# A change to a kernel

A Trainium2 kernel in raw Bass. Each change is traced through the code before it is run; then its result is given, and at the end why.

## The inputs

From the reference program:

~~~python
kernel_name = 'mk_vit_tower_d2_tok_img4096_r4_0674cf'
~~~

The reference program's inputs, by name, type and shape:

~~~text
x: float32 [16, 128, 64, 2]
L0_tok_log_dt: float32 [128]
L0_tok_B: float32 [128, 64, 2]
L0_tok_inv_A_real: float32 [128, 64]
L0_tok_A_imag: float32 [128, 64]
L0_attn_Wq: float32 [1024, 1024]
L0_attn_Wk: float32 [1024, 256]
L0_attn_Wv: float32 [1024, 256]
L0_attn_Wo: float32 [1024, 1024]
L0_ffn_route_w: float32 [8, 1024]
L0_ffn_A: float32 [8, 16, 1024]
L0_ffn_Bw: float32 [8, 1024, 16]
L1_ffn_W_base: float32 [1024, 1024]
L1_ffn_b_base: float32 [1024]
L1_ffn_enc0: float32 [32, 1024]
L1_ffn_enc1: float32 [8, 1024]
L1_ffn_coefs0: float32 [3, 1024, 32]
L1_ffn_coefs1: float32 [3, 1024, 8]
L1_ffn_mask0: bool [3, 1024, 32]
L1_ffn_mask1: bool [3, 1024, 8]
~~~

## The kernel

This version passes the check below. Parts that the changes do not touch are left out, as marked.

~~~python
import math
from contextlib import ExitStack
import numpy as np
import concourse.bass as bass
from concourse import mybir
DEBUG = None
FLAG_FROM = 0.0
F32 = mybir.dt.float32
BF16 = mybir.dt.bfloat16
F32R = mybir.dt.float32r
U32 = mybir.dt.uint32
U8 = mybir.dt.uint8
# ... lines 13 to 15 left out
P = 128
C, T, N = 16, 128, 64
L = 1024
KC = L // P
HEADS, KV, DH = 32, 8, 32
GRP = HEADS // KV
NQKV = L + 2 * KV * DH
# ... lines 23 to 28 left out
LB = 128
LA = L // LB
HC = 8
NCH = T // HC
def s4d_phase(nc, d, cst, s4d_out, qbuf, wload):
    ctx = ExitStack()
    with ctx:
        sb = lambda name, shape, dt=F32: ctx.enter_context(nc.sbuf_tensor(name, shape, dt))
        sem = lambda name: ctx.enter_context(nc.semaphore(name))
# ... lines 38 to 40 left out
        xT = sb("xT", [P, T, C])
# ... lines 42 to 63 left out
        ps = ctx.enter_context(nc.psum_tensor("ps", [P, 8, 512], F32))
# ... lines 65 to 71 left out
        with nc.Block() as block:
# ... lines 73 to 97 left out
            def _(dve):
# ... lines 99 to 168 left out
                def turns(i):
# ... lines 170 to 177 left out
                    V.tensor_tensor(chunk, chunk, rnd[:, :], ALU.subtract).then_inc(s_a1, 1)
# ... lines 179 to 183 left out
                def mix(i):
                    for par in range(2):
# ... lines 186 to 193 left out
                        V.tensor_tensor(Qd[:, par, :, :], Q[:, bass.ds(q_at(k), HC), :], Ed[:, par, :, :], ALU.mult).then_inc(s_qd, 1)
# ... lines 195 to 215 left out
            def _(pe):
                pe.wait_ge(d_cst, 16 * len(cst))
# ... lines 218 to 253 left out
            def _(act):
                A = nc.scalar.activation
                act.wait_ge(d_par, 64)
                A(dt[:, :], logdt[:, :], ACT.Exp)
                A(Ar[:, :], invA[:, :], ACT.Exp).then_inc(s_exp1, 1)
# ... lines 259 to 261 left out
                A(dec[:, :, :], dec[:, :, :], ACT.Exp).then_inc(s_exp2, 1)
# ... lines 263 to 265 left out
                A(ang[:, :, :, :], ang[:, :, :, :], ACT.Sin, scale=TWO_PI).then_inc(s_sin, 1)
                bank = [0]
                def ev(dst, nb):
                    act.wait_ge(s_tr, bank[0] + 1)
                    A(dst, ps[:, bank[0] % 8, 0:nb * P].rearrange("p (k t) -> p k t", t=P), ACT.Copy).then_inc(s_ev, 1)
# ... lines 271 to 278 left out
                with act.Fori(0, NCH) as i:
                    act.wait_ge(s_turn, i + 1)
                    chunk = Q[:, bass.ds(q_at(i), HC), :]
                    A(chunk, chunk, ACT.Sin, scale=TWO_PI).then_inc(s_qs, 1)
# ... lines 283 to 290 left out
                def stage(i):
                    for par in range(2):
                        if not (isinstance(i, int) and i == 0):
                            act.wait_ge(d_st[par], 16 * i)
                        for q in range(HC // 4):
                            act.wait_ge(s_mm, 4 * i + 2 * par + q + 1)
                            A(ST[:, par, q * 512:(q + 1) * 512], ps[:, par * 2 + q, :], ACT.Copy).then_inc(s_st, 1)
# ... lines 298 to 308 left out
def attention_phase(nc, d, cst, s4d_out, HO, wraw, d_w):
    ctx = ExitStack()
    with ctx:
        sb = lambda name, shape, dt=F32: ctx.enter_context(nc.sbuf_tensor(name, shape, dt))
        sem = lambda name: ctx.enter_context(nc.semaphore(name))
        ident, nhalf, eps = cst["ident"], cst["nhalf"], cst["eps"]
        h3 = HO[:, :].rearrange("p (c l) -> p c l", l=L)
# ... lines 316 to 319 left out
        whi = sb("whi", [P, KC, NQKV], F32R); wlo = sb("wlo", [P, KC, NQKV], F32R)
        xn = sb("xn", [P, L]); xhi = sb("xhi", [P, KC, T], F32R); xlo = sb("xlo", [P, KC, T], F32R)
# ... lines 322 to 327 left out
        ps = ctx.enter_context(nc.psum_tensor("ps1", [P, 8, 512], F32))
        B_R, B_Q, B_S, B_PT, B_PV = 0, 2, 4, 6, 7
        KVD = KV * DH
        FREE = C - KC * NQKV // L
        d_c = sem("d_c"); d_h = sem("d_h")
        s_ln = sem("s_ln"); s_mv = sem("s_mv"); s_rs = sem("s_rs"); s_xn = sem("s_xn"); s_zero = sem("s_zero")
        s_tr = sem("s_tr1"); s_rev = sem("s_rev"); s_qkv = sem("s_qkv"); s_rp = sem("s_rp"); s_qk = sem("s_qk"); s_vn = sem("s_vn"); s_v = sem("s_v")
        s_tx = sem("s_tx"); s_txe = sem("s_txe"); s_xlo = sem("s_xlo")
        s_whi = sem("s_whi"); s_wlo = [sem("s_wlo0"), sem("s_wlo1")]
        s_sc = sem("s_sc"); s_mx = sem("s_mx"); s_nmx = sem("s_nmx"); s_exp = sem("s_exp"); s_rc = sem("s_rc"); s_pn = sem("s_pn"); s_pt = sem("s_pt")
        s_pte = sem("s_pte"); s_pv = sem("s_pv"); s_pve = sem("s_pve")
        def wait(eng, s, i, per, extra):
            if late_enough(i, per, extra):
                eng.wait_ge(s, count(i, per, extra))
        with nc.Block() as block:
            @block.sync
            def _(sp):
                for t, name in ((mask, "mask"), (identb, "identb"), (cosr, "cosr"), (sinr, "sinr")):
                    sp.dma_start(t[:, :], d[name]).then_inc(d_c, 16)
                def load(c):
                    sp.dma_start(h3[:, bass.ds(c, 1), :].rearrange("p o (a b) -> p (o a) b", b=LB),
                                 s4d_out[bass.ds(c, 1), :, :, :].rearrange("o a t b -> t (o a) b")).then_inc(d_h, 16)
                load(0)
                with sp.Fori(1, FREE) as c:
                    sp.wait_ge(d_h, c * 16)
                    load(c)
                for j in range(2):
                    sp.wait_ge(s_wlo[j], 3)
                with sp.Fori(FREE, C) as c:
                    sp.wait_ge(d_h, c * 16)
                    load(c)
                sp.wait_ge(d_h, C * 16)
            def low_parts(eng, ops, j):
                for m in range(3):
                    k, n = slice(4 * j, 4 * j + 4), slice(m * 512, m * 512 + 512)
                    eng.wait_ge(s_whi, 2 * m + j + 1)
                    ops.tensor_tensor(wlo[:, k, n], wraw[:, k, n], whi[:, k, n].bitcast(F32), ALU.subtract).then_inc(s_wlo[j], 1)
# ... lines 365 to 384 left out
                def body(i, ahead):
                    rope(i, 0)
                    if ahead:
                        norm(i + 1)
                    rope(i, 1)
                    rope(i, 2)
# ... lines 391 to 397 left out
            def _(dve):
                V = nc.vector
                dve.wait_ge(d_c, 64)
                def stats(i):
                    dve.wait_ge(d_h, (i + 1) * 16)
                    V.bn_stats(st[:, 0, :], h3[:, bass.ds(i, 1), 0:512])
                    V.bn_stats(st[:, 1, :], h3[:, bass.ds(i, 1), 512:1024]).then_inc(s_ln, 1)
# ... lines 405 to 407 left out
                def normalise(i):
                    dve.wait_ge(s_rs, i * 2 + 2)
                    wait(dve, s_tx, i, 2, 0)
                    V.tensor_scalar(xn[:, :], h3[:, bass.ds(i, 1), :], mv[:, 0:1], rs[:, 0:1], ALU.subtract, ALU.mult).then_inc(s_xn, 1)
                def rope(i, m):
# ... lines 413 to 415 left out
                    src = ps[:, B_Q + m % 2, 0:w].rearrange("p (h e) -> p h e", e=DH)
# ... lines 417 to 422 left out
                    for half in range(2):
                        other = slice((1 - half) * 16, (1 - half) * 16 + 16)
                        own = slice(half * 16, half * 16 + 16)
# ... lines 426 to 428 left out
                def low_x(i):
                    wait(dve, s_qkv, i, 3, 0)
                    for half in range(2):
                        dve.wait_ge(s_txe, i * 2 + half + 1)
                        w = slice(4 * half, 4 * half + 4)
                        V.tensor_tensor(xlo[:, w, :].rearrange("p k t -> p (k t)"), ps[:, B_R + half, :],
                                        xhi[:, w, :].rearrange("p k t -> p (k t)").bitcast(F32), ALU.subtract).then_inc(s_xlo, 1)
# ... lines 436 to 439 left out
                def maxima(i, g):
                    dve.wait_ge(s_sc, i * NG + g + 1)
                    V.tensor_reduce(mx[:, g % 2, :], ps[:, B_S + g % 2, :].rearrange("p (h k) -> p h k", k=T), AX.X, ALU.max).then_inc(s_mx, 1)
# ... lines 443 to 451 left out
                def body(i, first, second, ahead):
                    for s in range(NG + 2):
                        if second and 1 <= s <= NG:
                            probabilities(i - 1, s - 1)
                        if second and s < NG:
                            maxima(i - 1, s)
                        if first and s == NG + 1:
                            rope(i, 2)
                        if first and s == 2:
                            rope(i, 0)
                        if ahead and s == 4:
                            stats(i + 1)
                        if ahead and s == 5:
                            normalise(i + 1)
                        if first and s == 6:
                            rope(i, 1)
                    if ahead:
                        low_x(i + 1)
                    if first:
                        values(i)
# ... lines 472 to 482 left out
            def _(pe):
                M = nc.tensor.matmul
# ... lines 485 to 506 left out
                def project(i, steps, split):
                    for step in steps:
# ... lines 509 to 517 left out
                        if split and k % 4 == 0:
                            pe.wait_ge(s_wlo[k // 4], m + 1)
# ... lines 520 to 525 left out
                def scores(i, g):
# ... lines 527 to 531 left out
                    M(out, qT[:, g // 4, g % 4, :], kT[:, g // 4, :, :].rearrange("p j t -> p (j t)"), start=False, stop=True).then_inc(s_sc, 1)
# ... lines 533 to 538 left out
                def values(i, g):
# ... lines 540 to 543 left out
                    M(ps[:, B_PV, :], Vt[:, (g // 4) * P:(g // 4 + 1) * P], pT[:, g % 2, :], start=True, stop=True).then_inc(s_pv, 1)
                STEPS = [0, 4, 8, 10, 12, 14, 16, 18, 20, 24, 24]
                def body(i, first, second, ahead):
                    for s in range(NG + 2):
                        if second and s >= 2:
                            probsT(i - 1, s - 2)
                        if second and s < NG and s > 0:
                            scores(i - 1, s)
                        if first:
                            project(i, range(STEPS[s], STEPS[s + 1]), not second)
                        if second and s == 0:
                            scores(i - 1, 0)
                        if first and s == NG + 1:
                            transpose_qk(i, 1, ahead)
                        if second and s >= 2:
                            values(i - 1, s - 2)
                        if first and s == NG:
                            transpose_qk(i, 0, ahead)
                    if ahead:
                        transpose_x(i + 1, False)
                    if first:
                        transpose_qk(i, 2, ahead)
                pe.wait_ge(d_c, 64)
# ... lines 567 to 569 left out
                with pe.Fori(2, C - 1) as i:
# ... lines 571 to 574 left out
            def _(act):
                A = nc.scalar.activation
                def evict_x(i):
                    wait(act, s_qkv, i, 3, 0)
                    for half in range(2):
                        act.wait_ge(s_tx, i * 2 + half + 1)
                        A(xhi[:, 4 * half:4 * half + 4, :].rearrange("p k t -> p (k t)"), ps[:, B_R + half, :], ACT.Copy).then_inc(s_txe, 1)
                def high_parts():
                    act.wait_ge(d_w, 48)
                    for m in range(3):
                        for j in range(2):
                            k, n = slice(4 * j, 4 * j + 4), slice(m * 512, m * 512 + 512)
                            A(whi[:, k, n], wraw[:, k, n], ACT.Copy).then_inc(s_whi, 1)
                def evict_qk(i, m):
                    act.wait_ge(s_tr, i * 3 + m + 1)
                    if m == 0:
                        wait(act, s_sc, i, NG, 0)
                        for jj in range(4):
                            rows = slice(32 * jj, 32 * jj + 32)
                            A(kT[rows, :, jj, :], ps[rows, B_R, 0:2 * T].rearrange("p (j t) -> p j t", t=T), ACT.Copy).then_inc(s_rev, 1)
                    else:
                        A(qT[:, m - 1, :, :].rearrange("p g t -> p (g t)"), ps[:, B_R + m % 2, :], ACT.Copy).then_inc(s_rev, 1)
                def exps(i, g):
                    act.wait_ge(s_nmx, i * NG + g + 1)
                    wait(act, s_pt, i, NG, g - 1)
                    for j in range(4):
                        last = A(pr[:, g % 2, j, :], ps[:, B_S + g % 2, j * T:(j + 1) * T], ACT.Exp, bias=mx[:, g % 2, j:j + 1], scale=SCALE,
                                 accum_out=rsum[:, g % 2, j:j + 1])
                    last.then_inc(s_exp, 1)
                def evict_pT(i, g):
                    act.wait_ge(s_pt, i * NG + g + 1)
                    wait(act, s_pv, i, NG, g - 1)
                    A(pT[:, g % 2, :], ps[:, B_PT, :], ACT.Copy).then_inc(s_pte, 1)
                def outputs(i, g):
                    act.wait_ge(s_pv, i * NG + g + 1)
                    for jj in range(4):
                        rows = slice(32 * jj, 32 * jj + 32)
                        last = A(h3[rows, bass.ds(i, 1), g * T:(g + 1) * T], ps[rows, B_PV, jj * T:(jj + 1) * T], ACT.Copy)
                    last.then_inc(s_pve, 1)
                def body(i, first, second, ahead):
                    for s in range(NG + 2):
                        if second and s >= 2:
                            evict_pT(i - 1, s - 2)
                        if first and s == NG + 1:
                            evict_qk(i, 0)
                        if second and s >= 3:
                            outputs(i - 1, s - 3)
                        if second and s < NG:
                            exps(i - 1, s)
                        if first and s == NG + 1:
                            evict_qk(i, 1)
                    if second:
                        outputs(i - 1, NG - 1)
                    if ahead:
                        evict_x(i + 1)
                    if first:
                        evict_qk(i, 2)
                act.wait_ge(s_zero, 1)
                high_parts()
                evict_x(0)
                body(0, True, False, True)
                body(1, True, True, True)
                with act.Fori(2, C - 1) as i:
# ... lines 638 to 644 stand in the diff
        sem = lambda name: ctx.enter_context(nc.semaphore(name))
        ident, eps, nhalf = cst["ident"], cst["eps"], cst["nhalf"]
        h3 = HO[:, :].rearrange("p (c l) -> p c l", l=L)
# ... lines 648 to 661 stand in the diff
        def wait(eng, s, i, per, extra):
            if late_enough(i, per, extra):
                eng.wait_ge(s, count(i, per, extra))
# ... lines 665 to 679 stand in the diff
                load(0)
                with sp.Fori(1, C) as c:
# ... lines 682 to 693 stand in the diff
                    pool.wait_ge(s_mv, i + 1)
                    nc.gpsimd.tensor_tensor(ve[:, :], mv[:, 1:2], eps[:, :], ALU.add).then_inc(s_rs, 1)
                    pool.wait_ge(s_rs, i * 2 + 1)
                    nc.gpsimd.tensor_tensor(rs[:, :], ve[:, :], nhalf[:, :], ALU.pow).then_inc(s_rs, 1)
                with pool.Fori(0, C - 1) as i:
                    body(i, True)
                body(C - 1, False)
# ... lines 701 to 706 stand in the diff
                    if half == 0:
                        dve.wait_ge(d_h, i * 16 + 16)
                    dve.wait_ge(s_wo, i * 2 + half + 1)
                    if half == 0:
                        dve.wait_ge(s_oc, i + 1)
                    V.tensor_tensor(h3[:, bass.ds(i, 1), w], ps[:, B_O + half, :], h0[:, w], ALU.add).then_inc(s_res, 1)
                def stats(i):
                    dve.wait_ge(s_res, i * 2 + 2)
                    V.tensor_copy(nop[:, 1:2], eps[:, :])
                    for half in range(2):
                        last = V.bn_stats(st[:, half, :], h3[:, bass.ds(i, 1), half * 512:half * 512 + 512])
# ... lines 718 to 721 left out
                def normalise(i):
                    dve.wait_ge(s_rs, i * 2 + 2)
                    wait(dve, s_tn, i, 2, 0)
                    V.tensor_scalar(xn[:, :], h3[:, bass.ds(i, 1), :], mv[:, 0:1], rs[:, 0:1], ALU.subtract, ALU.mult).then_inc(s_xn, 1)
# ... lines 726 to 733 left out
                    V.tensor_copy(atf[:, :], at[:, 0:1]).then_inc(s_top, 1)
                    dve.wait_ge(s_top, i * 4 + 3)
                    V.tensor_scalar(rw[:, :], iota8[:, :], atf[:, 0:1], top[:, 0:1], ALU.is_equal, ALU.mult).then_inc(s_top, 1)
                    dve.wait_ge(s_top, i * 4 + 4)
                    V.tensor_tensor(wh[:, :, :], ra[:, E:EA].rearrange("p (e r) -> p e r", r=R),
                                    rw[:, :].unsqueeze(2).to_broadcast([P, E, R]), ALU.mult).then_inc(s_wh, 1)
                def finish(i):
                    for half in range(2):
                        w = slice(half * 512, half * 512 + 512)
                        dve.wait_ge(s_up, i * 2 + half + 1)
# ... lines 744 to 759 stand in the diff
                body(C, False, True)
            @block.tensor
            def _(pe):
                M = nc.tensor.matmul
                pe.wait_ge(d_c, 16 * (3 + KC))
                for k in range(KC):
                    nc.tensor.transpose(ps[:, k, 0:E], route[:, k * P:(k + 1) * P], ident[0:E, 0:E])
                    nc.tensor.transpose(ps[:, k, E:EA], down[:, k * P:(k + 1) * P], ident[:, :]).then_inc(s_str, 1)
                for k in range(KC):
                    pe.wait_ge(s_sev, k + 1)
                    nc.tensor.transpose(ps[:, k, 0:P], upr[:, k, :, :].rearrange("p e r -> p (e r)"), ident[:, :]).then_inc(s_str, 1)
                pe.wait_ge(s_sev, 2 * KC)
                def transposes(done, bank, src, half):
# ... lines 773 to 787 stand in the diff
                            wait(pe, s_out, i, 2, half - 3)
                            transposes(s_tn, B_TN, xn, half)
                        pe.wait_ge(s_tne, i * 2)
                        wait(pe, s_rae, i, 1, -1)
                        for k in range(KC):
# ... lines 793 to 806 stand in the diff
                body(0, True, False)
                body(1, True, True)
                with pe.Fori(2, C) as i:
                    body(i, True, True)
                body(C, False, True)
# ... lines 812 to 824 stand in the diff
                            act.wait_ge(s_tn, (i - 1) * 2 + half + 1)
                            A(xT[:, 4 * half:4 * half + 4, :].rearrange("p k t -> p (k t)"), ps[:, B_TN + half, :], ACT.Copy).then_inc(s_tne, 1)
                        act.wait_ge(s_ra, i)
                        wait(act, s_wh, i, 1, -1)
                        A(ra[:, :], ps[:, B_RA, 0:EA], ACT.Copy).then_inc(s_rae, 1)
# ... lines 830 to 839 stand in the diff
TOP = int(math.log(L))
NV = 4
def correlation_phase(nc, d, cst, HO, vals, idxs, means, rstds):
    ctx = ExitStack()
    with ctx:
        sb = lambda name, shape, dt=F32: ctx.enter_context(nc.sbuf_tensor(name, shape, dt))
        sem = lambda name: ctx.enter_context(nc.semaphore(name))
        ident, eps, nhalf = cst["ident"], cst["eps"], cst["nhalf"]
        h3 = HO[:, :].rearrange("p (c l) -> p c l", l=L)
        fwd = sb("fwd", [P, 4, 2, K2])
        signs = sb("signs", [1, K2]); nyq = sb("nyq", [P, 2, 1])
        invE = sb("invE", [P, 2, K2 + 1]); invX = sb("invX", [1, K2 + 1]); invO = sb("invO", [P, 2, K2])
        y = sb("y", [P, L]); ev = sb("ev", [P, K1 + 1]); od = sb("od", [P, K1 + 1]); fold = sb("fold", [P, 2, 4, K2])
        foldT = sb("foldT", [P, 8, TG * T])
        sqr = sb("sqr", [P, 2, TG * T]); sqi = sb("sqi", [P, 4, TG * T]); power = sb("power", [P, 4, TG * T])
# ... lines 855 to 857 left out
        ps = ctx.enter_context(nc.psum_tensor("ps4", [P, 8, 512], F32))
        B_T, B_F, B_E, B_O = 0, 2, 6, 7
        d_c = sem("d_c4")
        s_ln = sem("s_ln4"); s_mv = sem("s_mv4"); s_rs = sem("s_rs4"); s_y = sem("s_y4"); s_keep = sem("s_keep"); s_ev = sem("s_ev4")
        s_fe = sem("s_fe"); s_od = sem("s_od"); s_fo = sem("s_fo"); s_t = sem("s_t4"); s_te = sem("s_te4"); s_f = sem("s_f4"); s_sq = sem("s_sq")
        s_pw = sem("s_pw"); s_inv = sem("s_inv"); s_even = sem("s_even"); s_corr = sem("s_corr"); s_mid = sem("s_mid"); s_max = sem("s_max"); s_idx = sem("s_idx")
        s_kv = sem("s_kv")
        def wait(eng, s, i, per, extra):
            if late_enough(i, per, extra):
                eng.wait_ge(s, count(i, per, extra))
        back = lambda t, hi, n: t[:, hi:hi - n:-1]
        with nc.Block() as block:
            @block.sync
            def _(sp):
                for t, name in ((fwd, "fwd"), (signs, "signs"), (nyq, "nyq"), (invE, "invE"), (invX, "invX"), (invO, "invO")):
                    sp.dma_start(t[tuple([slice(None)] * len(t.shape))], d[name]).then_inc(d_c, 16)
            @block.gpsimd
            def _(pool):
                G = nc.gpsimd
                def norm(t):
# ... lines 878 to 882 left out
                    G.tensor_copy(rstds[:, bass.ds(t, 1)], rs[:, :])
                    G.tensor_copy(means[:, bass.ds(t, 1)], mv[:, 0:1]).then_inc(s_keep, 1)
                def odd(t, k):
                    pool.wait_ge(s_y, t + 1)
                    wait(pool, s_fo, t, 3, 0)
                    G.tensor_tensor(od[:, 1:K1], y[:, 1:K1], back(y, L - 1, K1 - 1), ALU.subtract).then_inc(s_od, 1)
                    pool.wait_ge(s_od, t + 1)
                    wait(pool, s_t, t, 2, -2)
                    G.tensor_tensor(fold[:, k % 2, 1, 1:K2], od[:, 1:K2], back(od, K1 - 1, K2 - 1), ALU.subtract).then_inc(s_fo, 1)
# ... lines 892 to 899 left out
                def keep(t, k):
                    pool.wait_ge(s_idx, t + 1)
                    G.tensor_copy(vals[:, bass.ds(t, 1), :], vt[:, k % 2, :])
                    G.tensor_copy(idxs[:, bass.ds(t, 1), :], it[:, k % 2, :]).then_inc(s_kv, 1)
                def body(g, first, second):
                    for k in range(TG):
                        if first:
                            norm(g * TG + k)
                            odd(g * TG + k, k)
                        if second and k >= 1:
                            keep((g - 1) * TG + k - 1, k - 1)
                    if second:
                        keep((g - 1) * TG + TG - 1, TG - 1)
                    if first:
                        powers(g)
                body(0, True, False)
                body(1, True, True)
                with pool.Fori(2, C // TG) as g:
# ... lines 918 to 920 left out
            def _(dve):
                V = nc.vector
                def fold_tile(t, k):
# ... lines 924 to 933 left out
                    V.tensor_scalar(y[:, :], h3[:, bass.ds(t, 1), :], mv[:, 0:1], rs[:, 0:1], ALU.subtract, ALU.mult).then_inc(s_y, 1)
# ... lines 935 to 956 left out
                def body(g, first, second):
                    for k in range(TG):
                        if first:
                            fold_tile(g * TG + k, k)
                        if second and k >= 1:
                            largest((g - 1) * TG + k - 1, k - 1)
                    if second:
                        largest((g - 1) * TG + TG - 1, TG - 1)
# ... lines 965 to 970 left out
            def _(pe):
                M = nc.tensor.matmul
# ... lines 973 to 981 left out
                def forward(g):
                    pe.wait_ge(s_te, (g + 1) * 2 * TG)
                    for j in range(4):
                        odd, mc = divmod(j, 2)
                        cols = slice(mc * P, (mc + 1) * P)
                        for part in range(2):
                            wait(pe, s_sq, g, 8, 2 * j + part - 3)
                            out = ps[:, B_F + 2 * (j % 2) + part, :]
                            src = 2 * odd + part
# ... lines 991 to 998 left out
                def inverse(t, k):
# ... lines 1000 to 1003 left out
                    M(ps[:, B_E, 0:K2 + 1], sqi[0:1, 0, rows], invX[0:1, :], start=False, stop=True).then_inc(s_inv, 1)
# ... lines 1005 to 1008 left out
                pe.wait_ge(d_c, 96)
                def body(g, first, second):
                    for k in range(TG):
                        if first:
                            transposes(g * TG + k, k)
                        if second:
                            if k == 0:
                                pe.wait_ge(s_pw, g * 4)
                            inverse((g - 1) * TG + k, k)
                    if first:
                        forward(g)
# ... lines 1020 to 1025 left out
            def _(act):
                A = nc.scalar.activation
                def body(g, first, second):
                    for k in range(TG):
                        if first:
                            t = g * TG + k
                            if k == 0:
                                wait(act, s_f, g, 8, 0)
                            for half in range(2):
                                act.wait_ge(s_t, t * 2 + half + 1)
                                A(foldT[:, 4 * half:4 * half + 4, k * T:(k + 1) * T], ps[:, B_T + half, :].rearrange("p (q t) -> p q t", t=T),
                                  ACT.Copy).then_inc(s_te, 1)
                        if second:
                            u = (g - 1) * TG + k
                            act.wait_ge(s_inv, u * 2 + 1)
                            wait(act, s_corr, u, 1, 0)
                            A(even[:, :], ps[:, B_E, 0:K2 + 1], ACT.Copy).then_inc(s_even, 1)
                    if first:
                        for j in range(4):
                            for part in range(2):
                                act.wait_ge(s_f, g * 8 + 2 * j + part + 1)
                                if part == 0:
                                    wait(act, s_pw, g, 4, j - 1)
                                elif j == 0:
                                    wait(act, s_inv, g, 2 * TG, 0)
                                dst = sqi[:, j, :] if part else sqr[:, j % 2, :]
                                A(dst, ps[:, B_F + 2 * (j % 2) + part, :], ACT.Square).then_inc(s_sq, 1)
# ... lines 1053 to 1057 left out
def shift_phase(nc, d, cst, HO, vals, idxs, means, rstds, scale, shift):
    ctx = ExitStack()
    with ctx:
        sb = lambda name, shape, dt=F32: ctx.enter_context(nc.sbuf_tensor(name, shape, dt))
        sem = lambda name: ctx.enter_context(nc.semaphore(name))
        ident = cst["ident"]
        h3 = HO[:, :].rearrange("p (c l) -> p c l", l=L)
# ... lines 1065 to 1070 left out
        ps = ctx.enter_context(nc.psum_tensor("ps5", [P, 512], F32))
        s = sem("s_chain5"); s_d = sem("s_diff"); s_e = sem("s_exp5"); s_f = sem("s_flag"); s_ft = sem("s_flagT"); s_r = sem("s_roll")
        with nc.Block() as block:
# ... lines 1074 to 1082 left out
            def _(dve):
# ... lines 1084 to 1091 left out
                V.tensor_tensor(ex[:, :, :], v, v[:, :, 0:1].to_broadcast([P, C, NV]), ALU.subtract).then_inc(s_d, 1)
# ... lines 1093 to 1128 left out
                with dve.If(general > 0):
# ... lines 1130 to 1145 left out
                    with dve.Fori(0, C) as t:
# ... lines 1147 to 1149 left out
                        V.tensor_scalar(y[:, :], tile, means[:, bass.ds(t, 1)], rstds[:, bass.ds(t, 1)], ALU.subtract, ALU.mult).then_inc(s_r, 1)
                        with dve.Fori(0, 2 * NV) as q:
# ... lines 1152 to 1164 left out
                            V.scalar_tensor_tensor(tile, ra[:, :], wv[:, bass.ds(t, 1), bass.ds(q, 1)], tile, ALU.mult, ALU.add).then_inc(s_r, 1)
                    V.memset(scale[:, :], 1.0)
                    V.memset(shift[:, :], 0.0)
def fourier_weights_phase(nc, d, cst, weff):
    ctx = ExitStack()
    with ctx:
        sb = lambda name, shape, dt=F32: ctx.enter_context(nc.sbuf_tensor(name, shape, dt))
        sem = lambda name: ctx.enter_context(nc.semaphore(name))
# ... lines 1173 to 1178 left out
        ps = ctx.enter_context(nc.psum_tensor("ps6", [P, 8, 512], F32))
        d_co = sem("d_co"); d_ba = [sem(f"d_ba{k}") for k in range(2)]; d_wb = [sem(f"d_wb{k}") for k in range(2)]; d_en = sem("d_en")
        s_c = sem("s_c6"); s_ws = sem("s_ws"); s_wf = sem("s_wf"); s_wfe = sem("s_wfe"); s_w = sem("s_w6"); s_we = sem("s_we6")
        s_ba = sem("s_ba")
        with nc.Block() as block:
            @block.sync
            def _(sp):
# ... lines 1186 to 1195 left out
                for k in range(2):
                    if k:
                        sp.wait_ge(s_w, KC)
                    sp.dma_start(wb[:, :, :], d["L1_ffn_W_base"][:, k * L // 2:(k + 1) * L // 2].rearrange("(k p) n -> p k n", p=P)).then_inc(d_wb[k], 16)
            @block.vector
            def _(dve):
                V = nc.vector
                dve.wait_ge(d_co, 64 * KC)
# ... lines 1204 to 1209 left out
            def _(pe):
                M = nc.tensor.matmul
# ... lines 1212 to 1237 left out
            def _(act):
                A = nc.scalar.activation
                act.wait_ge(s_wf, 1)
                A(wf[:, :].rearrange("p (h n) -> p h n", h=2), ps[0:RR, 0:2, :], ACT.Copy, scale=0.5).then_inc(s_wfe, 1)
                for n in range(2 * KC):
                    dc, half = divmod(n, 2)
                    act.wait_ge(s_w, n + 1)
                    A(weff[:, dc, half * 512:(half + 1) * 512], ps[:, 2 + n % 4, :], ACT.Copy).then_inc(s_we, 1)
def output_phase(nc, d, cst, HO, scale, shift, weff, out):
    ctx = ExitStack()
    with ctx:
        sb = lambda name, shape, dt=F32: ctx.enter_context(nc.sbuf_tensor(name, shape, dt))
        sem = lambda name: ctx.enter_context(nc.semaphore(name))
# ... lines 1251 to 1253 left out
        h3 = sb("h3", [P, 2, L]); xn = sb("xn7", [P, L]); xT = sb("xT7", [P, 2, KC, T]); hb = sb("hb", [P, 2, L]); o = sb("o7", [P, 2, L])
        st = sb("st7", [P, 2, 6]); mv = sb("mv7", [P, 2]); ve = sb("ve7", [P, 1]); rs = sb("rs7", [P, 1]); nop = sb("nop7", [P, 4])
        ps = ctx.enter_context(nc.psum_tensor("ps7", [P, 8, 512], F32))
        d_b = sem("d_b7"); d_out = [sem("d_out0"), sem("d_out1")]
        s_h = sem("s_h7"); s_ln = sem("s_ln7"); s_mv = sem("s_mv7"); s_rs = sem("s_rs7"); s_xn = sem("s_xn7"); s_hb = sem("s_hb7")
        s_t = sem("s_t7"); s_te = sem("s_te7"); s_mm = sem("s_mm7"); s_o = sem("s_o7")
        def wait(eng, s, i, per, extra):
            if late_enough(i, per, extra):
                eng.wait_ge(s, count(i, per, extra))
# ... lines 1263 to 1268 left out
        with nc.Block() as block:
            @block.sync
            def _(sp):
                sp.dma_start(bias[:, :], d["L1_ffn_b_base"].rearrange("(a n) -> a n", a=1).to_broadcast([P, L])).then_inc(d_b, 16)
                def store(i):
                    for p in range(2):
                        sp.wait_ge(s_o, i * 4 + 2 * p + 2)
                        sp.dma_start(out[bass.ds(i * 2 + p, 1), :, :].rearrange("o t l -> t (o l)"), o[:, p, :]).then_inc(d_out[p], 16)
# ... lines 1277 to 1281 left out
            def _(pool):
                G = nc.gpsimd
                pool.wait_ge(d_b, 16)
                def body(i):
                    for p in range(2):
                        pool.wait_ge(s_mv, i * 2 + p + 1)
                        G.tensor_tensor(ve[:, :], mv[:, 1:2], eps[:, :], ALU.add).then_inc(s_rs, 1)
                        pool.wait_ge(s_rs, i * 4 + 2 * p + 1)
                        G.tensor_tensor(rs[:, :], ve[:, :], nhalf[:, :], ALU.pow).then_inc(s_rs, 1)
                        wait(pool, s_o, i, 4, 2 * p - 2)
                        G.tensor_tensor(hb[:, p, :], h3[:, p, :], bias[:, :], ALU.add).then_inc(s_hb, 1)
                pairs(pool, body, NP - 1)
            @block.vector
            def _(dve):
                V = nc.vector
                def norm(i, p):
# ... lines 1298 to 1310 left out
                    V.tensor_scalar(xn[:, :], h3[:, p, :], mv[:, 0:1], rs[:, 0:1], ALU.subtract, ALU.mult).then_inc(s_xn, 1)
# ... lines 1312 to 1320 left out
                def body(i):
                    if isinstance(i, int) and i == 0:
                        norm(0, 0)
                        norm(0, 1)
                        return
                    if isinstance(i, int) and i == NP:
                        add(NP - 1, 0)
                        add(NP - 1, 1)
                        return
                    for p in range(2):
                        add(i - 1, p)
                        norm(i, p)
# ... lines 1333 to 1338 left out
            def _(pe):
                M = nc.tensor.matmul
# ... lines 1341 to 1348 left out
                def product(i, p):
                    pe.wait_ge(s_te, i * 4 + 2 * p + 2)
                    for half in range(2):
                        wait(pe, s_o, i, 4, 2 * p + half - 3)
                        for k in range(KC):
                            last = M(ps[:, 4 + 2 * p + half, :], xT[:, p, k, :], weff[:, k, half * 512:half * 512 + 512], start=(k == 0), stop=(k == KC - 1))
                        last.then_inc(s_mm, 1)
                transposes(0, 0)
                def body(i, more):
                    transposes(i, 1)
                    product(i, 0)
                    if more:
                        transposes(i + 1, 0)
                    product(i, 1)
                body(0, True)
                with pe.Fori(1, NP - 1) as i:
# ... lines 1365 to 1367 left out
            def _(act):
                def body(i):
                    for p in range(2):
                        wait(act, s_mm, i, 4, 2 * p - 2)
                        for half in range(2):
                            act.wait_ge(s_t, i * 4 + 2 * p + half + 1)
                            nc.scalar.activation(xT[:, p, 4 * half:4 * half + 4, :].rearrange("p k t -> p (k t)"), ps[:, 2 * p + half, :], ACT.Copy).then_inc(s_te, 1)
                pairs(act, body, NP - 1)
def constants():
# ... lines 1377 to 1381 left out
    pos = np.arange(T, dtype=np.float32)
# ... lines 1383 to 1393 left out
    c["mask"] = np.tile(np.where(np.tril(np.ones((T, T), bool)), 0.0, -1e30).astype(np.float32), (1, GRP)).astype(bf16)
# ... lines 1395 to 1423 left out
def build(nc, d, out, s4d_out):
    ctx = ExitStack()
    with ctx:
        sb = lambda name, shape, dt=F32: ctx.enter_context(nc.sbuf_tensor(name, shape, dt))
        cst = {"ident": sb("ident", [P, P]), "iota_b": sb("iota_b", [P, LB]), "quarter": sb("quarter", [P, 1]), "avec": sb("avec", [P, LA]),
               "eps": sb("eps", [P, 1]), "nhalf": sb("nhalf", [P, 1])}
        H = sb("H", [P, C * L])
        with nc.semaphore("d_w") as d_w:
            wraw = H[:, C * L - KC * NQKV:].rearrange("p (k n) -> p k n", n=NQKV)
            def wload(sp):
                at = 0
                for name in ("L0_attn_Wk", "L0_attn_Wv", "L0_attn_Wq"):
                    w = d[name].shape[1]
                    sp.dma_start(wraw[:, :, at:at + w], d[name].rearrange("(k p) n -> p k n", p=P)).then_inc(d_w, 16)
                    at += w
# ... lines 1439 to 1448 stand in the diff
        shift_phase(nc, d, cst, H, vals, idxs, means, rstds, scale, shift)
        weff = sb("weff", [P, KC, L])
        fourier_weights_phase(nc, d, cst, weff)
        output_phase(nc, d, cst, H, scale, shift, weff, out)
        if DEBUG in ("B1", "B2"):
            with nc.semaphore("dbg") as dbg, nc.Block() as block:
                @block.sync
                def _(sp):
                    sp.dma_start(out.rearrange("c t l -> t c l"), H[:, :].rearrange("p (c l) -> p c l", l=L)).then_inc(dbg, 16)
                    sp.wait_ge(dbg, 16)
            return
def kernel(**inputs):
# ... lines 1461 to 1469 left out
    kind = "ExternalOutput" if DEBUG == "A" else "Internal"
    s4d_out = nc.dram_tensor("s4d_out", [C, LA, T, LB], F32, kind=kind).ap()
    out = nc.dram_tensor("out", [C, T, L], F32, kind="ExternalOutput").ap()
    build(nc, aps, out, s4d_out)
    r = _run(nc, [arrays], core_ids=[0])
    return r.results[0]["out"]
~~~

## The check

Each version is built for the chip and then run in the instruction-level simulator with its race detector on. The run must end, and the outputs must be finite and agree with the reference within bounds. A version can fail by a data race, a semaphore race, a deadlock, NaN or inf, wrong values, a read of memory that it has not written, or a refusal by the build. The simulator fills memory that was never written with NaN and refuses most reads of bytes that still belong to an earlier tile.

## Change 1, to the kernel above

~~~diff
--- before.py
+++ after.py
@@ -638,7 +638,7 @@
                     body(i, True, True, True)
                 body(C - 1, True, True, False)
                 body(C, False, True, False)
-def lora_phase(nc, d, cst, s4d_out, HO, wo, adapt, up):
+def lora_phase(nc, d, cst, s4d_out, HO, adapt, up):
     ctx = ExitStack()
     with ctx:
         sb = lambda name, shape, dt=F32: ctx.enter_context(nc.sbuf_tensor(name, shape, dt))
@@ -648,14 +648,17 @@
         EA = E + E * R
         down = sb("down", [P, L]); route = sb("route", [E, L]); upr = sb("upr", [P, KC, E, R])
         iota8 = sb("iota8", [P, E])
-        h0 = sb("h0", [P, L]); oc = sb("oc", [P, L]); xn = sb("xn2", [P, L]); xT = sb("xT2", [P, KC, T])
+        h0 = sb("h0", [P, L])
+        wo = sb("wo", [P, KC, L]); whi = sb("wohi", [P, KC, L], F32R); wlo = sb("wolo", [P, KC, L], F32R)
+        ohi = sb("ohi", [P, L], F32R); olo = sb("olo", [P, L], F32R)
+        xn = sb("xn2", [P, L]); xT = sb("xT2", [P, KC, T])
         st = sb("st2", [P, 2, 6]); mv = sb("mv2", [P, 2]); ve = sb("ve3", [P, 1]); rs = sb("rs2", [P, 1]); nop = sb("nop2", [P, 4])
         ra = sb("ra", [P, EA]); top = sb("top", [P, 8]); at = sb("at", [P, 8], U32); atf = sb("atf", [P, 1])
         rw = sb("rw", [P, E]); wh = sb("wh", [P, E, R]); whT = sb("whT", [P, T])
         ps = ctx.enter_context(nc.psum_tensor("ps2", [P, 8, 512], F32))
         B_O, B_TN, B_UP, B_RA, B_WH = 2, 4, 4, 6, 7
-        d_c = sem("d_c2"); d_wo = sem("d_wo"); d_h = sem("d_h2")
-        s_str = sem("s_str"); s_sev = sem("s_sev")
+        d_c = sem("d_c2"); d_wo = [sem("d_wo0"), sem("d_wo1")]; d_h = sem("d_h2")
+        s_str = sem("s_str"); s_sev = sem("s_sev"); s_whi = sem("s_wohi"); s_wlo = [sem("s_wolo0"), sem("s_wolo1")]; s_ohi = sem("s_ohi")
         s_oc = sem("s_oc"); s_to = sem("s_to"); s_toe = sem("s_toe"); s_tn = sem("s_tn"); s_tne = sem("s_tne"); s_wo = sem("s_wo"); s_res = sem("s_res"); s_ln = sem("s_ln2"); s_mv = sem("s_mv2")
         s_rs = sem("s_rs2"); s_xn = sem("s_xn2"); s_ra = sem("s_ra"); s_rae = sem("s_rae"); s_top = sem("s_top"); s_wh = sem("s_wh")
         s_wht = sem("s_wht"); s_whe = sem("s_whe"); s_up = sem("s_up"); s_out = sem("s_out2")
@@ -665,15 +668,15 @@
         with nc.Block() as block:
             @block.sync
             def _(sp):
-                src = d["L0_attn_Wo"].rearrange("(jh jj gi e) n -> jj e jh gi n", jh=2, jj=4, gi=4)
-                for jj in range(4):
-                    for jh in range(2):
-                        sp.dma_start(wo[32 * jj:32 * jj + 32, 4 * jh:4 * jh + 4, :], src[jj, :, jh, :, :]).then_inc(d_wo, 16)
                 sp.dma_start(down[:, :], d["L0_ffn_A"].rearrange("e r n -> (e r) n")).then_inc(d_c, 16)
                 sp.dma_start(route[:, :], d["L0_ffn_route_w"]).then_inc(d_c, 16)
                 sp.dma_start(iota8[:, :], d["iota_b"][:, 0:E]).then_inc(d_c, 16)
                 for k in range(KC):
                     sp.dma_start(upr[:, k, :, :], d["L0_ffn_Bw"][:, k * P:(k + 1) * P, :].rearrange("e o r -> o e r")).then_inc(d_c, 16)
+                src = d["L0_attn_Wo"].rearrange("(jh jj gi e) n -> jj e jh gi n", jh=2, jj=4, gi=4)
+                for jh in range(2):
+                    for jj in range(4):
+                        sp.dma_start(wo[32 * jj:32 * jj + 32, 4 * jh:4 * jh + 4, :], src[jj, :, jh, :, :]).then_inc(d_wo[jh], 16)
                 def load(c):
                     sp.dma_start(h0[:, :].rearrange("p (a b) -> p a b", b=LB),
                                  s4d_out[bass.ds(c, 1), :, :, :].rearrange("o a t b -> t (o a) b")).then_inc(d_h, 16)
@@ -682,12 +685,19 @@
                     sp.wait_ge(s_res, c * 2)
                     load(c)
                 sp.wait_ge(d_h, C * 16)
+            def low_parts(eng, ops, j):
+                for jh in range(2):
+                    k = slice(4 * jh + 2 * j, 4 * jh + 2 * j + 2)
+                    eng.wait_ge(s_whi, jh + 1)
+                    ops.tensor_tensor(wlo[:, k, :], wo[:, k, :], whi[:, k, :].bitcast(F32), ALU.subtract).then_inc(s_wlo[j], 1)
             @block.gpsimd
             def _(pool):
                 def own(i):
                     wait(pool, s_wo, i, 2, 0)
-                    nc.gpsimd.tensor_copy(oc[:, :], h3[:, bass.ds(i, 1), :]).then_inc(s_oc, 1)
+                    pool.wait_ge(s_ohi, i + 1)
+                    nc.gpsimd.tensor_tensor(olo[:, :], h3[:, bass.ds(i, 1), :], ohi[:, :].bitcast(F32), ALU.subtract).then_inc(s_oc, 1)
                 own(0)
+                low_parts(pool, nc.gpsimd, 1)
                 def body(i, ahead):
                     if ahead:
                         own(i + 1)
@@ -701,6 +711,7 @@
             @block.vector
             def _(dve):
                 V = nc.vector
+                low_parts(dve, V, 0)
                 dve.wait_ge(d_c, 16 * (3 + KC))
                 def residual(i, half):
                     w = slice(half * 512, half * 512 + 512)
@@ -744,16 +755,16 @@
                         o = h3[:, bass.ds(i, 1), w]
                         V.tensor_tensor(o, ps[:, B_UP + half, :], o, ALU.add).then_inc(s_out, 1)
                 def body(i, first, second):
+                    if first:
+                        residual(i, 0)
                     if second:
                         choose(i - 1)
                     if first:
-                        residual(i, 0)
                         residual(i, 1)
                         stats(i)
+                        normalise(i)
                     if second:
                         finish(i - 1)
-                    if first:
-                        normalise(i)
                 body(0, True, False)
                 with dve.Fori(1, C) as i:
                     body(i, True, True)
@@ -773,15 +784,21 @@
                     for k in range(4):
                         last = nc.tensor.transpose(ps[:, bank + half, k * P:(k + 1) * P], src[:, (4 * half + k) * P:(4 * half + k + 1) * P], ident[:, :])
                     last.then_inc(done, 1)
-                def output(i, half):
+                def output(i, half, split):
                     wait(pe, s_res, i, 2, half - 1)
                     if half == 0:
                         pe.wait_ge(s_oc, i + 1)
-                        pe.wait_ge(d_wo, 16 * 8)
                     for k in range(KC):
-                        last = M(ps[:, B_O + half, :], oc[:, k * T:(k + 1) * T], wo[:, k, half * 512:half * 512 + 512], start=(k == 0), stop=(k == KC - 1))
+                        if split and half == 0 and k % 2 == 0:
+                            pe.wait_ge(s_wlo[k // 2 % 2], k // 4 + 1)
+                        out, n, o = ps[:, B_O + half, :], slice(half * 512, half * 512 + 512), slice(k * T, (k + 1) * T)
+                        M(out, ohi[:, o], whi[:, k, n], start=(k == 0), stop=False)
+                        M(out, ohi[:, o], wlo[:, k, n], start=False, stop=False)
+                        last = M(out, olo[:, o], whi[:, k, n], start=False, stop=(k == KC - 1))
                     last.then_inc(s_wo, 1)
                 def body(i, first, second):
+                    if first:
+                        output(i, 0, not second)
                     if second:
                         pe.wait_ge(s_xn, i)
                         for half in range(2):
@@ -793,14 +810,11 @@
                             last = M(ps[:, B_RA, 0:EA], xT[:, k, :], adapt[:, k, :], start=(k == 0), stop=(k == KC - 1))
                         last.then_inc(s_ra, 1)
                     if first:
-                        output(i, 0)
+                        output(i, 1, not second)
                     if second:
                         pe.wait_ge(s_wh, i)
                         wait(pe, s_whe, i, 1, -1)
                         nc.tensor.transpose(ps[:, B_WH, 0:P], wh[:, :, :].rearrange("p e r -> p (e r)"), ident[:, :]).then_inc(s_wht, 1)
-                    if first:
-                        output(i, 1)
-                    if second:
                         pe.wait_ge(s_whe, i)
                         for half in range(2):
                             M(ps[:, B_UP + half, :], whT[:, :], up[:, half * 512:half * 512 + 512], start=True, stop=True).then_inc(s_up, 1)
@@ -812,13 +826,22 @@
             @block.scalar
             def _(act):
                 A = nc.scalar.activation
+                def own(i):
+                    wait(act, s_wo, i, 2, 0)
+                    A(ohi[:, :], h3[:, bass.ds(i, 1), :], ACT.Copy).then_inc(s_ohi, 1)
+                own(0)
                 for k in range(KC):
                     act.wait_ge(s_str, k + 1)
                     A(adapt[:, k, :], ps[:, k, 0:EA], ACT.Copy).then_inc(s_sev, 1)
                 for k in range(KC):
                     act.wait_ge(s_str, KC + k + 1)
                     A(up[:, k * P:(k + 1) * P], ps[:, k, 0:P], ACT.Copy).then_inc(s_sev, 1)
-                def body(i, first, second):
+                for jh in range(2):
+                    act.wait_ge(d_wo[jh], 64)
+                    k = slice(4 * jh, 4 * jh + 4)
+                    A(whi[:, k, :], wo[:, k, :], ACT.Copy).then_inc(s_whi, 1)
+                own(1)
+                def body(i, first, second, ahead):
                     if second:
                         wait(act, s_ra, i, 1, -1)
                         for half in range(2):
@@ -830,10 +853,13 @@
                         act.wait_ge(s_wht, i)
                         wait(act, s_up, i, 2, -2)
                         A(whT[:, :], ps[:, B_WH, 0:P], ACT.Copy).then_inc(s_whe, 1)
-                body(1, True, True)
-                with act.Fori(2, C) as i:
-                    body(i, True, True)
-                body(C, False, True)
+                    if ahead:
+                        own(i + 1)
+                body(1, True, True, True)
+                with act.Fori(2, C - 1) as i:
+                    body(i, True, True, True)
+                body(C - 1, True, True, False)
+                body(C, False, True, False)
 K1, K2 = L // 2, L // 4
 NLAG = K1 + 1
 TG = 4
@@ -1439,10 +1465,9 @@
             s4d_phase(nc, d, cst, s4d_out, H, wload)
             attention_phase(nc, d, cst, s4d_out, H, wraw, d_w)
         with ExitStack() as wctx:
-            wo = wctx.enter_context(nc.sbuf_tensor("wo", [P, KC, L], F32))
             adapt = wctx.enter_context(nc.sbuf_tensor("adapt", [P, KC, E + E * R], F32))
             up = wctx.enter_context(nc.sbuf_tensor("up", [P, L], F32))
-            lora_phase(nc, d, cst, s4d_out, H, wo, adapt, up)
+            lora_phase(nc, d, cst, s4d_out, H, adapt, up)
         vals, idxs = sb("vals", [P, C, 8]), sb("idxs", [P, C, 8])
         means, rstds, scale, shift = (sb(name, [P, C]) for name in ("means", "rstds", "scale", "shift"))
         correlation_phase(nc, d, cst, H, vals, idxs, means, rstds)
~~~

### Trace

1. Hunks in order.
- `lora_phase` loses parameter `wo`. The phase now allocates `wo`, `whi`, `wlo` ([P, 8, 1024]) and `ohi`, `olo` ([P, 1024]); `oc` goes.
- `d_wo` becomes two semaphores. `s_whi`, `s_wlo[0..1]` and `s_ohi` are new.
- Sync issues the small loads first, then the eight `wo` loads, four per `d_wo[jh]`.
- `low_parts` is new. Pool `own` subtracts into `olo`.
- Vector runs `low_parts` first; `residual(i,0)` moves ahead of `choose(i-1)`, and `normalise(i)` ahead of `finish(i-1)`.
- Tensor `output` issues three products per k into bank 2+half. `output(i,0)` moves to the body's front, `output(i,1)` ahead of the `wh` transpose.
- Scalar gains `own`, the `whi` copies and an `ahead` argument. `build` drops `wo`.

2. Space, bytes per partition. `H` is 65536. Constants are 512+512+4+32+4+4 = 1068. `down` loads "(e r) n" into P rows, so E*R = 128 is assumed. The line defining E is left out; with E = 8, `adapt` is 8*136*4 = 4352, and `up` is 4096. `wo`, `whi`, `wlo` are 3*32768 = 98304. `down`, `route`, `upr`, `h0`, `ohi`, `olo`, `xn`, `xT` are 8*4096 = 32768. The small tensors (`ra` 544, `wh` 512, `whT` 512, `iota8` 32, `rw` 32, the rest 148) are 1780. The total is 207904. The Trainium skill's SBUF page gives about 208 KiB usable, so about 4,900 remain. Padding about twenty small tensors to 32 bytes adds a few hundred. It fits if that is the builder's limit.

3. Operand legality. `ohi` and `whi` are F32R written by scalar `Copy`; `olo` and `wlo` are F32R written by `tensor_tensor` with `.bitcast(F32)` on the subtracted operand. `xhi`, `whi` and `xlo` in attention have these forms. `olo` is written in SBUF by Pool, which touches no PSUM here. Both matmul operands are F32R, stationary 128 columns and moving 512, one bank of output. The [P,1,L] view beside a [P,L] tile also occurs in `residual`. All operands start at partition 0, so no vector instruction has SBUF inputs in different quadrants.

4. Who writes `wo` before `whi` reads it? Four DMAs increment `d_wo[jh]` by 16 each, and scalar waits for 64, the full sum. No partial count is waited for, so interleaved completions cannot satisfy it early. `d_c` is waited only at 16*(3+KC), also the total.

5. Split weights. Scalar copies k 0..3 (`s_whi` 1), then 4..7 (`s_whi` 2). Vector, j=0, writes `wlo` k 0..1 after 1 and 4..5 after 2. Pool, j=1, writes 2..3 and 6..7. Tensor waits `s_wlo[k // 2 % 2], k // 4 + 1`: k=0 gives [0]≥1, k=2 [1]≥1, k=4 [0]≥2, k=6 [1]≥2. Each matches the writer of those slices and implies its `whi`. Each of the two semaphores has one incrementing engine. Half 1 follows half 0 in the same queue, and `split` is true for tile 0 only, so every later use is covered.

6. Startup, is there a cycle? Scalar `own(0)` has i=0 and presumably no wait; `late_enough` is left out. It sets `s_ohi`=1. Pool `own(0)` waits 1 and sets `s_oc`=1, then sits in `low_parts`. Scalar evacuates both transpose sets; tensor needs only `d_c` and `s_sev`. Scalar makes `whi`, then `own(1)` waits `s_wo`≥2. Tensor `output(0,0)` needs `s_oc`≥1 and the `s_wlo` counts, all produced before scalar's wait. `output(0,1)` has count 0. So `s_wo` reaches 2, and `own(1)` proceeds.

7. Trip i=1. Tensor `output(1,0)` needs `s_res`≥1 (vector `residual(0,0)`) and `s_oc`≥2. Pool body(0) starts with `own(1)`, needing `s_wo`≥2 and `s_ohi`≥2: both met. Pool then takes `s_mv`≥1 and gives `s_rs`=2, so `normalise(0)` sets `s_xn`=1. Tensor transposes, scalar evicts, the `ra` product follows. Vector body(1): `residual(1,0)` needs `s_wo`≥3, given at tensor's front; `choose(0)` needs `ra`, which tensor produces before `output(1,1)`; `residual(1,1)` needs `s_wo`≥4, which does not depend on `choose(0)`. It closes.

8. Does the early `normalise(i)` deadlock? It needs `s_rs`≥2i+2. Pool body(i) first runs `own(i+1)`, needing `s_wo`≥2i+2 and `s_ohi`≥i+2. Scalar's `own(i+1)` ends body(i), after the `whT` copy, which needs `s_wht`≥i. Tensor gets there once `s_wh`≥i from `choose(i-1)`, earlier in vector's body. Nothing on that chain needs `finish(i-1)`: scalar's `s_up` wait is 2i-2, met by the preceding trip. Tensor's `s_out` wait is 2i+half-3, for i=5 values 7 and 8; `finish(3)` ends at 8 and stands in vector body(4), whose `s_up` counts come from tensor body(4). No cycle.

9. Can scalar `own(i+1)` overwrite `ohi` while Pool still reads it? `s_wo`≥2i+2 means tensor finished `output(i,1)`; tensor had waited `s_oc`≥i+1, incremented by the Pool instruction that read `ohi`. `olo` has Pool's own `s_wo` wait. `residual(i,0)` overwrites `h3[i]` after `s_oc`≥i+1; Pool's instruction had waited for `s_ohi`≥i+1, so both readers are finished.

10. Banks. `output(i,0)` into bank 2 waits `s_res`≥2i-1 (the reader of tile i-1, half 0); `output(i,1)` into bank 3 waits 2i. The initial transposes used banks 2 and 3, but `s_sev`≥2*KC precedes body(0). Each group is 24 products with one start and one stop, and no other group shares the bank. Banks 4,5: the up products follow `s_tne`≥2i, and the next transposes wait for `s_out`. Banks 6 and 7 keep their `s_rae` and `s_whe` waits.

11. Reordered vector neighbours. `stats(i)` waits `s_res`≥2i+2 before reading `h3`. `normalise(i)` directly follows, but its `s_rs` wait passes through Pool's wait on `s_mv`, so `mv` has landed. It overwrites `xn` after `s_tn`≥2i. `finish(i-1)` touches tile i-1 only, landed by the `s_res` wait of trip i-1. `choose` has lines left out; its `ra` comes before tensor's later work, and the prior `wh` transpose precedes that `ra` product on tensor. `h0` is reloaded only after `s_res`≥2c, both halves read.

12. Last trips. Scalar runs own(0), own(1), own(2) in body(1), and own(3..15) in the loop i=2..14. Body(15) and body(16) have none. `s_ohi` ends at 16; Pool needs 16 for own(15). Counts agree. Arithmetic keeps hi·hi, hi·lo and lo·hi, dropping only lo·lo, the same split attention uses, so values should stay close.

13. Weighing. No fault emerged. The riskiest new access is scalar's overwrite of `ohi`, closed by `wait(act, s_wo, i, 2, 0)` through tensor's `s_oc` wait. Remaining doubt lies in the tight space and the hidden lines of `choose`. A pass is expected.

Verdict before the run: it passes the check (chance of passing: 85 in 100).

### Result

The version passed the check.

## Why change 1 passed

A near version failed with a semaphore race:

~~~text
SemaphoreRace: Activation (I-3779) waits for semaphore $157 d_wo >= 64, which can be met by SP (I-3258) (incremented it to 16), SP (I-3259) (incremented it to 32), SP (I-3260) (incremented it to 48), SP (I-3261) (incremented it to 64) and also by SP (I-3262) (incremented it to 80), SP (I-3263) (incremented it to 96), SP (I-3264) (incremented it to 112), SP (I-3265) (incremented it to 128): on hardware the wait may pass after either.
~~~

From that version to this one (the hunks that bear on the fault; 3 others are left out):

~~~diff
--- before.py
+++ after.py
@@ -658,5 +658,5 @@
         ps = ctx.enter_context(nc.psum_tensor("ps2", [P, 8, 512], F32))
         B_O, B_TN, B_UP, B_RA, B_WH = 2, 4, 4, 6, 7
-        d_c = sem("d_c2"); d_wo = sem("d_wo"); d_h = sem("d_h2")
+        d_c = sem("d_c2"); d_wo = [sem("d_wo0"), sem("d_wo1")]; d_h = sem("d_h2")
         s_str = sem("s_str"); s_sev = sem("s_sev"); s_whi = sem("s_wohi"); s_wlo = [sem("s_wolo0"), sem("s_wolo1")]; s_ohi = sem("s_ohi")
         s_oc = sem("s_oc"); s_to = sem("s_to"); s_toe = sem("s_toe"); s_tn = sem("s_tn"); s_tne = sem("s_tne"); s_wo = sem("s_wo"); s_res = sem("s_res"); s_ln = sem("s_ln2"); s_mv = sem("s_mv2")
@@ -677,5 +677,5 @@
                 for jh in range(2):
                     for jj in range(4):
-                        sp.dma_start(wo[32 * jj:32 * jj + 32, 4 * jh:4 * jh + 4, :], src[jj, :, jh, :, :]).then_inc(d_wo, 16)
+                        sp.dma_start(wo[32 * jj:32 * jj + 32, 4 * jh:4 * jh + 4, :], src[jj, :, jh, :, :]).then_inc(d_wo[jh], 16)
                 def load(c):
                     sp.dma_start(h0[:, :].rearrange("p (a b) -> p a b", b=LB),
@@ -839,5 +838,5 @@
                     A(up[:, k * P:(k + 1) * P], ps[:, k, 0:P], ACT.Copy).then_inc(s_sev, 1)
                 for jh in range(2):
-                    act.wait_ge(d_wo, 64 * (jh + 1))
+                    act.wait_ge(d_wo[jh], 64)
                     k = slice(4 * jh, 4 * jh + 4)
                     A(whi[:, k, :], wo[:, k, :], ACT.Copy).then_inc(s_whi, 1)
~~~

The easiest place to break was the first read of `wo`. Eight DMAs fill it, four per half of k, and scalar copies each half into `whi` as soon as that half is in. The near version counted all eight on one `d_wo` and waited for `64 * (jh + 1)`. Its message says the wait for 64 can be met by I-3258 to I-3261 (16 to 64) and also by I-3262 to I-3265 (80 to 128).

The deciding rule comes from the message, and the Trainium skill's DMA page agrees. Each DMA adds its 16 as separate +1 writes from engines that finish independently. With several DMAs in flight on one semaphore, a partial count does not tell whose data landed. The `whi` copy for `jh` 0 could therefore read parts of `wo` that had not arrived.

Here `.then_inc(d_wo[jh], 16)` puts exactly four DMAs on each semaphore, and `act.wait_ge(d_wo[jh], 64)` asks for its full total, so no DMA of the other half can contribute. In the kernel before the change one `d_wo` was safe because its only wait was `16 * 8`, the total of all eight. The stale read on a chip is not run.

The trace in hindsight. The forecast was right. Step 4 decided it: four increments of 16 per `d_wo[jh]`, a wait for 64, "the full sum", and no partial count for interleaved completions to satisfy. That is the property the near version lacked. Steps 5, 9 and 10 close the `wlo`, `ohi` and bank risks with counts that recompute correctly. Step 2 assumed E = 8 and E*R = 128 and was unsure of the builder's limit; the pass settles that the kernel fits. Step 6 leaned on the left-out `late_enough`, and step 11 on the left-out lines of `choose`; the pass shows no fault there in the simulator.

To carry over. When a single wait for all of a group of DMAs is split into earlier waits for parts, check that each part has its own semaphore, or that the increments a wait does not count are ordered after that wait or after the increments it counts, and that each wait asks for the full total of the DMAs it counts.
